# A change to a kernel

A Trainium2 kernel in raw Bass. Each change is traced through the code before it is run; then its result is given, and at the end why.

## The inputs

The reference program's inputs, by name, type and shape:

~~~text
x: float32 [8, 256, 512]
ctx_2048: float32 [8, 256, 512]
L0_xattn_ssm_kernel: float32 [32, 512]
L0_xattn_D: float32 [32]
L0_ffn_w1: float32 [2048, 512]
L0_ffn_b1: float32 [2048]
L0_ffn_w2: float32 [512, 2048]
L0_ffn_b2: float32 [512]
L1_xattn_context_lens: int32 [1]
L1_xattn_Wq: float32 [512, 512]
L1_xattn_bq: float32 [512]
L1_xattn_gq: float32 [512]
L1_xattn_Wk: float32 [512, 512]
L1_xattn_bk: float32 [512]
L1_xattn_gk: float32 [512]
L1_xattn_Wv: float32 [512, 512]
L1_xattn_bv: float32 [512]
L1_xattn_Wk_img: float32 [512, 512]
L1_xattn_bk_img: float32 [512]
L1_xattn_gk_img: float32 [512]
L1_xattn_Wv_img: float32 [512, 512]
L1_xattn_bv_img: float32 [512]
L1_xattn_Wo: float32 [512, 512]
L1_xattn_bo: float32 [512]
L1_ffn_wa: float32 [512, 16]
L1_ffn_rg: float32 [16, 512, 256]
L1_ffn_rgb: float32 [16, 256]
L1_ffn_rw1: float32 [16, 512, 256]
L1_ffn_rb1: float32 [16, 256]
L1_ffn_rw2: float32 [16, 256, 512]
L1_ffn_rb2: float32 [16, 512]
L1_ffn_sg: float32 [2, 512, 256]
L1_ffn_sgb: float32 [2, 256]
L1_ffn_sw1: float32 [2, 512, 256]
L1_ffn_sb1: float32 [2, 256]
L1_ffn_sw2: float32 [2, 256, 512]
L1_ffn_sb2: float32 [2, 512]
~~~

## The kernel

This version passes the check below. Parts that the changes do not touch are left out, as marked.

~~~python
from contextlib import ExitStack, contextmanager
import numpy as np
import concourse.bass as bass
from concourse import mybir
from concourse.alu_op_type import AluOpType as ALU
ACT = mybir.ActivationFunctionType
AX = mybir.AxisListType
F32 = mybir.dt.float32
BF16 = mybir.dt.bfloat16
I32 = mybir.dt.int32
U32 = mybir.dt.uint32
P = 128
B, S, D = 8, 256, 512
TOK = B * S
NT = TOK // P
# ... lines 16 to 29 left out
        self.engine, self.sem, self.start, self.n, self.i, self.per = engine, sem, 0, 0, None, 0
# ... lines 31 to 96 left out
        sem = k.semaphore
# ... lines 98 to 213 left out
        sem = k.semaphore
# ... lines 215 to 423 left out
        sem = k.semaphore
# ... lines 425 to 529 left out
        sem = lambda name: k.semaphore(("f_" + name))
# ... lines 531 to 856 left out
def stage_keys_values(k, ahead, qw, ow, vectors, ks, v_hi, v_lo, x_mean, x_rstd, qs, kb, k_hi, k_lo):
    nc = k.nc
    with ExitStack() as ctx:
# ... lines 860 to 877 left out
        sem = lambda name: k.semaphore(("k_" + name))
# ... lines 879 to 894 left out
        splits = lambda i: sum(1 if is_key(j) else TPB for j in range(1, i + 1))
        stores = lambda i: sum(KEY_INCS for j in range(i % 2, i + 1, 2) if is_key(j))
# ... lines 897 to 951 left out
        def _(act):
            def split_source(i):
# ... lines 954 to 958 left out
                else:
                    if batch(i):
                        act.wait_ge(k_psum, 2 * (ITEMS.index(("q", batch(i) - 1)) + 1))
# ... lines 962 to 1103 left out
        def _(pe):
# ... lines 1105 to 1138 left out
            def turn_x(b):
                for t in range(TPB):
                    pe.wait_ge(xn_ready, b * TPB + t + 1)
                    if b:
                        pe.wait_ge(c_low, splits(ITEMS.index(("q", b - 1)) - 1) + t + 1)
# ... lines 1144 to 1190 left out
        sem = lambda name: k.semaphore(("at_" + name))
        b_loaded, dve_step, maxes_zeroed, stat_done = (sem(n) for n in ("bl", "dve", "mz", "sd"))
        s_psum, max_read, maxes_ready, m_psum, maxT_ready, st_psum, exped, p_high, p_low, o_psum, o_read = (
            sem(n) for n in ("sp", "mr", "mx", "mp", "mt", "stp", "ex", "ph", "pl", "op", "od"))
# ... lines 1195 to 1474 left out
                pe.matmul(psP[1][:, 0:S], k.ones[:, :], diag[:, :, :].rearrange("p t q -> p (t q)"), start=True, stop=True)\
                  .then_inc(r_psum, 1)
            def turn_out(c):
                pe.wait_ge(o_read, (c + 1) * G)
                if c:
                    pe.wait_ge(y_added, c * TPB)
                if queried(c + 3):
                    pe.wait_ge(squared, (nth(c + 3) + 1) * 2 * DC)
                for t in range(TPB):
                    for d in range(DC):
                        last = pe.transpose(psP[t][:, d * P:(d + 1) * P], o[c % 2][:, t, d * P:(d + 1) * P], k.ident[:, :])
                    last.then_inc(ot_psum, 1)
            def project(c, t, h):
                if h == 0:
                    pe.wait_ge(ot_low, c * TPB + t + 1)
                    if c == 0:
                        pe.wait_ge(bias_low, 1)
                    if t and queried(c + 3):
                        pe.wait_ge(normed, (nth(c + 3) + 1) * DC)
                    pe.matmul(psP[t][:, :], ones_b[:, :], bo_parts[:, :], start=True, stop=False)
                for d in (2 * h, 2 * h + 1):
                    last = three_products(pe, psP[t][:, :], [a[:, d, t * P:(t + 1) * P] for a in (o_hi, o_lo)],
                                          [ow[:, s, d, :] for s in range(2)], False, d == DC - 1)
                if h:
                    last.then_inc(y_psum, 1)
            for b, u in STEPS:
                g = b * G + u
                if unit(g):
                    transposed_scores(g)
                if unit(g + 2):
                    scores(g + 2)
                if unit(g + 1):
                    turn_maxes(g + 1)
                if unit(g - 2):
                    values(g - 2)
                if u in (2, 3) and queried(b + 2):
                    turn_x(b, nth(b + 2), u - 2)
                for c in range(B):
                    if (b, u) == turn_step(c):
                        turn_out(c)
                    for t in range(TPB):
                        for h in range(2):
                            if (b, u) == project_step(c, t, h):
                                project(c, t, h)
                if u == 0 and queried(b + 1):
                    spread(b, nth(b + 1))
                if u == 4 and queried(b + 2):
                    q = nth(b + 2)
                    pe.wait_ge(x_low, q * TPB + 2)
                    query_highs(0, range(DC))
                    query_lows(0)
                    if b >= 2:
                        pe.wait_ge(y_added, (b - 1) * TPB)
                    elif q:
                        pe.wait_ge(normed, q * DC)
                    query_highs(1, range(2))
                if u == 5 and queried(b + 2):
                    query_highs(1, range(2, DC))
                    query_lows(1)
                    pe.wait_ge(squared, nth(b + 2) * 2 * DC + 2)
                    query_highs(2, range(DC))
                if u == 6 and queried(b + 2):
                    query_lows(2)
                    pe.wait_ge(squared, nth(b + 2) * 2 * DC + 4)
                    query_highs(3, range(DC))
                    query_lows(3)
                if u == 7 and queried(b + 2):
                    query_sums(g, nth(b + 2))
E_N = 16
SH_N = 2
FE = 256
F2 = FE // P
CHUNK = 256
ST = CHUNK // P
CH = TOK // CHUNK
BLK = 128
NBLK = (2 * TOK + E_N * (BLK - 1)) // BLK
FLOOR = 0.498
OWN_RAW = 3
LENT_RAW = 4
# ... lines 1555 to 1561 stand in the diff
EARLY = [CH - 2, CH - 1] + list(range(CH - 4))
# ... lines 1563 to 1569 stand in the diff
        sb = lambda name, shape, dt: ctx.enter_context(nc.sbuf_tensor(name, shape, dt))
        two = lambda name, shape, dt: [sb(f"{name}{i}", shape, dt) for i in range(2)]
        wa = sb("r_wa", [P, DC, E_N], F32)
        mean, var, tmp, rstd, gain, shift = (sb(f"r_{n}", [P, NT], F32) for n in ("mean", "var", "tmp", "rstd", "gain", "shift"))
        xn, xT = two("r_xn", [P, D], F32), two("r_xT", [P, DC, P], F32)
        rows = [sb(f"r_rows{i}", [P, 2, D], BF16) for i in range(SETS)]
        turned = [kept[q // ST][:, q % ST, :, :].rearrange("p s (c t) -> p s c t", c=DC) for q in range(SETS)]
        ex = sb("r_exp", [P, NT, E_N], F32)
        bias_raw = sb("r_braw", [P, D], F32)
        psX = [ctx.enter_context(nc.psum_tensor(f"ps_rx{i}", [P, D], F32)) for i in range(SETS)]
        psL = ctx.enter_context(nc.psum_tensor("ps_rl", [P, NT * E_N], F32))
        raw = [sb(f"r_raw{i}", [P, 1024], F32) for i in range(6)]
        w_loaded, w_high = [k.semaphore(f"r_w{i}") for i in range(6)], k.semaphore("r_whi")
        rows_high, rows_low = k.semaphore("r_rh"), k.semaphore("r_rl")
        dst = [(sgu, e, m) for e in range(SH_N) for m in range(2)] + [(sd, e, 0) for e in range(SH_N)]
        place = lambda n, s: (dst[n][0][:, s, dst[n][1], dst[n][2], :] if n < 4 else dst[n][0][:, s, dst[n][1], :])
        sem = lambda name: k.semaphore(("r_" + name))
        wa_loaded, dve_step, var_ready, rstd_ready, xn_ready, added, x_psum, xT_ready, x_high, x_low, logits, exped = (
            sem(n) for n in ("wa", "dve", "var", "rstd", "xn", "add", "xp", "xT", "xh", "xl", "log", "ex"))
        bias_zeroed, bias_loaded, bias_high, x_stored, scaled = (sem(n) for n in ("bz", "bl", "bh", "xst", "sca"))
        rows_stored, turned_stored = ([sem(f"{n}{i}") for i in range(SETS)] for n in ("rs", "ts"))
        block = ctx.enter_context(nc.Block())
        chunks = lambda a: a.rearrange("p (c t) -> p c t", c=DC)
        rows_dram = k.scratch["rows"].rearrange("(t p) d -> t p d", p=P)
        mid_dram = k.scratch["mid"].rearrange("(t p) d -> t p d", p=P)
        @block.sync
        def _(sp):
            sp.dma_start(wa[:, :, :], k.ins["L1_ffn_wa"].rearrange("(c p) e -> p c e", p=P)).then_inc(wa_loaded, 16)
            sp.wait_ge(bias_zeroed, 1)
            for at in (0, LO_AT, HI_AT):
                sp.dma_start(bias_raw[at:at + E_N, :], k.ins["L1_ffn_rb2"]).then_inc(bias_loaded, 16)
            for at in (0, LO_AT):
                sp.dma_start(bias_raw[at + E_N:at + E_N + SH_N, :], k.ins["L1_ffn_sb2"]).then_inc(bias_loaded, 16)
            for n in range(6):
                src = k.ins[("L1_ffn_sg", "L1_ffn_sw1")[dst[n][2]] if n < 4 else "L1_ffn_sw2"][dst[n][1], :, :]
                sp.dma_start(raw[n][:, :].rearrange("p (c n) -> p c n", c=D // P if n < 4 else F2),
                             src.rearrange("(c p) n -> p c n", p=P)).then_inc(w_loaded[n], 16)
            for t in range(NT):
                q = t % SETS
                sp.wait_ge(rows_low, t + 1)
                sp.dma_start(rows_dram[t, :, :], rows[q][:, :, :].rearrange("p s d -> p (s d)")).then_inc(rows_stored[q], 16)
                sp.wait_ge(x_low, t + 1)
                sp.dma_start(k.scratch["turned"][t, :, :], turned[q].rearrange("p s c t -> p (s c t)")).then_inc(turned_stored[q], 16)
                sp.wait_ge(added, t + 1)
                sp.dma_start(mid_dram[t, :, :], k.x[:, t, :]).then_inc(x_stored, 16)
            for q in range(SETS):
                sp.wait_ge(rows_stored[q], 16 * NT // SETS)
                sp.wait_ge(turned_stored[q], 16 * NT // SETS)
            sp.wait_ge(x_stored, 16 * NT)
        @block.gpsimd
        def _(pool):
            pool.memset(bias_raw[:, :], 0.0).then_inc(bias_zeroed, 1)
            pool.wait_ge(var_ready, 1)
            for tiles in (slice(0, FRONT), slice(FRONT, NT)):
                pool.tensor_tensor(rstd[:, tiles], var[:, tiles], k.pow_half[:, tiles], ALU.pow).then_inc(rstd_ready, 1)
            for n in range(6):
                pool.wait_ge(w_loaded[n], 16)
                pool.tensor_copy(place(n, 0), raw[n][:, :]).then_inc(w_high, 1)
            k.clear_retired(pool)
        @block.vector
        def _(dve):
            link = Link(dve, dve_step)
            mean_var(link, dve, stats, mean[:, :], var[:, :], tmp[:, :], LN_EPS)
            dve.sem_inc(var_ready, 1)
            def scales(n, tiles):
                dve.wait_ge(rstd_ready, n)
                dve.tensor_scalar(gain[:, tiles], rstd[:, tiles], 1.0, None, ALU.add).then_inc(scaled, 1)
                dve.scalar_tensor_tensor(shift[:, tiles], mean[:, tiles], -1.0, rstd[:, tiles], ALU.mult, ALU.mult).then_inc(scaled, 1)
            def normalise(t):
                if t >= 2:
                    dve.wait_ge(x_psum, t - 1)
                    dve.wait_ge(rows_low, t - 1)
                dve.tensor_scalar(xn[t % 2][:, :], k.x[:, t, :], mean[:, t:t + 1], rstd[:, t:t + 1], ALU.subtract, ALU.mult).then_inc(xn_ready, 1)
            def split(t):
                q = t % SETS
                dve.wait_ge(rows_high, t + 1)
                dve.tensor_tensor(rows[q][:, 1, :], xn[t % 2][:, :], rows[q][:, 0, :], ALU.subtract).then_inc(rows_low, 1)
                dve.wait_ge(x_high, t + 1)
                dve.tensor_tensor(turned[q][:, 1, :, :], chunks(psX[q][:, :]), turned[q][:, 0, :, :], ALU.subtract).then_inc(x_low, 1)
            def weight_lows(n):
# ... lines 1650 to 1680 left out
                    last = pe.matmul(psL[:, t * E_N:(t + 1) * E_N], xT[t % 2][:, c, :], wa[:, c, :], start=(c == 0), stop=(c == DC - 1))
                last.then_inc(logits, 1)
            pe.wait_ge(wa_loaded, 16)
            turn(0)
            turn(1)
            for t in range(NT):
                score(t)
                if t + 2 < NT:
                    turn(t + 2)
        @block.scalar
        def _(act):
            for t in range(NT):
                q = t % SETS
                act.wait_ge(xn_ready, t + 1)
                if t >= SETS:
                    act.wait_ge(rows_stored[q], 16 * (t // SETS))
                act.activation(rows[q][:, 0, :], xn[t % 2][:, :], ACT.Copy).then_inc(rows_high, 1)
                act.wait_ge(x_psum, t + 1)
                if t >= 2:
                    act.wait_ge(logits, t - 1)
                act.activation(xT[t % 2][:, :, :], chunks(psX[q][:, :]), ACT.Copy).then_inc(xT_ready, 1)
                if t >= SETS:
                    act.wait_ge(turned_stored[q], 16 * (t // SETS))
                act.activation(turned[q][:, 0, :, :], chunks(psX[q][:, :]), ACT.Copy).then_inc(x_high, 1)
                if t in (0, FRONT):
                    act.wait_ge(scaled, 2 if t == 0 else 4)
                act.activation(k.x[:, t, :], k.x[:, t, :], ACT.Identity, bias=shift[:, t:t + 1], scale=gain[:, t:t + 1]).then_inc(added, 1)
            act.wait_ge(logits, NT)
            act.activation(ex[:, :, :].rearrange("p t e -> p (t e)"), psL[:, :], ACT.Exp, scale=-1.0).then_inc(exped, 1)
            act.wait_ge(bias_loaded, 16 * 5)
            act.activation(down_bias[:, :], bias_raw[:, :], ACT.Copy).then_inc(bias_high, 1)
def stage_route_and_shared(k, xaff, sgu, sd, down_bias, xT, W, bias_rows, expert, token, target, weight, e_rows, e_yo, fetched, late_shares):
    nc = k.nc
    with ExitStack() as ctx:
        sb = lambda name, shape, dt: ctx.enter_context(nc.sbuf_tensor(name, shape, dt))
        two = lambda name, shape, dt: [sb(f"{name}{i}", shape, dt) for i in range(2)]
        spare = W[:, E_N - 2:E_N, :, :, :].rearrange("p e h c f -> p (e h c f)").bitcast(F32)
        taken = [0]
        def early(width, dt=F32):
            taken[0] += width
            a = spare[:, taken[0] - width:taken[0]]
            return a if dt is F32 else a.bitcast(dt)
        best = early(NT * 8).rearrange("p (t n) -> p t n", t=NT)
        index = early(NT * 8, U32).rearrange("p (t n) -> p t n", t=NT)
        indexf = early(NT * 8).rearrange("p (t n) -> p t n", t=NT)
        iota_e = sb("s_iota_e", [P, E_N], F32)
        table_of = lambda n=NT: early(n * E_N).rearrange("p (t e) -> p t e", e=E_N)
        shares = table_of()
        sharesT = sb("s_sharesT", [P, NT - 4, P], BF16)
        iota_j = sb("s_iota_j", [P, NBLK], F32)
        hot = [table_of() for i in range(2)]
        both = table_of()
        before = sb("s_before", [P, P], F32)
        pos = table_of()
        run = [table_of(NT + 1) for i in range(2)]
        blocks = [sb(f"s_blocks{i}", [P, E_N], F32) for i in range(2)]
        start = sb("s_start", [P, E_N], F32)
        slotf = sb("s_slotf", [P, 2, NT], F32)
        slots = sb("s_slots", [P, 2, NT], U32)
        entries = sb("s_entries", [P, 2, NT, 2], F32)
        table = sb("s_table", [NBLK, BLK, 2], F32)
        wf = two("s_wf", [P, NBLK], F32)
        targetf, wrap = sb("s_targetf", [P, NBLK], F32), sb("s_wrap", [P, NBLK], F32)
        total = sb("s_total", [P, NT], F32)
        warm = sb("s_warm", [P, 1], F32)
        x = sb("s_x", [P, ST, D], F32)
        gf = two("s_gf", [P, F2, CHUNK], F32)
        y_hi, y_lo = sb("s_yhi", [P, SH_N, F2, CHUNK], BF16), sb("s_ylo", [P, SH_N, F2, CHUNK], BF16)
        own_raw = [sb(f"s_raw{i}", [P, DC, FE], F32)[:, :, :] for i in range(OWN_RAW)]
        lent = W[:, E_N - 4:E_N, :, :, :].rearrange("p e h c f -> p (e h c f)").bitcast(F32)
        lent_raw = [lent[:, i * DC * FE:(i + 1) * DC * FE].rearrange("p (c f) -> p c f", c=DC) for i in range(2 * LENT_RAW)]
        LENT_END, SPARE_END = 2 * (E_N - 4), 2 * (E_N - 2)
        def place_of(n):
            if n < LENT_END:
                return n % RAW_N
            if n < SPARE_END:
                return RAW_N + n - LENT_END
            return (n - SPARE_END) % OWN_RAW
        def raw_at(n):
            place = place_of(n)
# ... lines 1761 to 1766 stand in the diff
        psR = ctx.enter_context(nc.psum_tensor("ps_sr", [P, 2, NT * E_N], F32))
        psG = [ctx.enter_context(nc.psum_tensor(f"ps_sg{i}", [P, F2, CHUNK], F32)) for i in range(2)]
        psU = [ctx.enter_context(nc.psum_tensor(f"ps_su{i}", [P, F2, CHUNK], F32)) for i in range(2)]
        psD = [ctx.enter_context(nc.psum_tensor(f"ps_sd{i}", [P, D], F32)) for i in range(ST)]
        psTab = ctx.enter_context(nc.psum_tensor("ps_stab", [P, 2, NBLK], F32))
        sem = lambda name: k.semaphore(("s_" + name))
        consts, both_ready, counted, dve_step, slots_ready, scattered = (sem(n) for n in ("co", "bo", "ct", "dve", "sl", "sc"))
        gu_psum, gelu_done, y_full, y_high, y_low, d_psum, d_added = (
            sem(n) for n in ("gu", "ge", "yf", "yh", "yl", "dp", "da"))
# ... lines 1776 to 1781 stand in the diff
        turned_dram = k.scratch["turned"].rearrange("(i s) p d -> i p s d", s=ST)
        mid_dram = k.scratch["mid"].rearrange("(t p) d -> t p d", p=P)
        table_dram = k.scratch["slots"]
        W_half = lambda n, h: W[:, n // 2, h, :, n % 2 * FE:(n % 2 + 1) * FE]
        rows_loaded, x_stored, late_loaded = fetched
        x_tile = lambda i, s: (x[:, s, :], e_yo[s], e_rows[s].bitcast(F32))[X_PLACE[i]]
        x_uses = lambda i: [n for n in range(i + 1) if X_PLACE[n] == X_PLACE[i]]
        experts_of = lambda i: range(FIRST_E[i], FIRST_E[i + 1])
        shares_of = lambda tile: late_shares[0:K_ROWS, tile - ST * LATE[0], :] if tile // ST in LATE else (
            sharesT[0:K_ROWS, tile if tile < ST * LATE[0] else tile - 2 * ST, :])
        turned_shares = lambda h: psD[h][:, :].bitcast(BF16).rearrange("p (t q) -> p t q", t=NT // 2)
        @block.sync
# ... lines 1794 to 1800 stand in the diff
                src = k.ins[("L1_ffn_rg", "L1_ffn_rw1")[n % 2]][n // 2, :, :].rearrange("(p c) f -> p c f", c=DC)
                sp.dma_start(raw_at(n), src).then_inc(raw_loaded[place_of(n)], 16)
            def load_x(i, s):
                if len(x_uses(i)) > 1:
                    sp.wait_ge(x_stored[s], 16 * (x_uses(i)[-2] + 1))
                sp.dma_start(x_tile(i, s), mid_dram[EARLY[i] * ST + s, :, :]).then_inc(x_loaded[X_PLACE[i]][s], 16)
            def store_x(i, s):
                sp.wait_ge(d_added, i * ST + s + 1)
                if i:
                    sp.wait_ge(x_stored[s], 16 * i)
                sp.dma_start(mid_dram[EARLY[i] * ST + s, :, :], x_tile(i, s)).then_inc(x_stored[s], 16)
            for n in range(RAW_N):
                load_raw(n)
            sp.wait_ge(table_set, 2)
            sp.dma_start(table_dram.rearrange("(j p) w -> j p w", p=BLK), table[:, :, :]).then_inc(table_stored, 16)
            sp.dma_start(bias_rows[0:E_N, 0:FE], k.ins["L1_ffn_rgb"]).then_inc(rows_got, 16)
            sp.dma_start(bias_rows[0:E_N, FE:], k.ins["L1_ffn_rb1"]).then_inc(rows_got, 16)
            for i in range(3):
                for s in range(ST):
                    load_x(i, s)
# ... lines 1821 to 1827 stand in the diff
                        for s in range(ST):
# ... lines 1829 to 1835 stand in the diff
            for s in range(ST):
                store_x(CN - 2, s)
            sp.wait_ge(gu_psum, (CN - 1) * SH_N)
            sp.dma_start(xT[0][:, :, :, :].rearrange("p s h d -> p s (h d)"), turned_dram[LATE[0], :, :, :]).then_inc(late_loaded, 16)
            for s in range(ST):
                sp.wait_ge(x_stored[s], 16 * (CN - 1))
            for s in range(ST):
                store_x(CN - 1, s)
            sp.wait_ge(rows_got, 32)
        @block.gpsimd
        def _(pool):
            pool.iota(iota_e[:, :], [[1, E_N]], base=0, channel_multiplier=0, allow_small_or_imprecise_dtypes=True).then_inc(consts, 1)
            pool.iota(iota_j[:, :], [[1, NBLK]], base=0, channel_multiplier=0, allow_small_or_imprecise_dtypes=True).then_inc(consts, 1)
            for s in range(2):
                pool.iota(entries[:, s, :, 0], [[P, NT]], base=s * TOK, channel_multiplier=1,
                          allow_small_or_imprecise_dtypes=True).then_inc(consts, 1)
            pool.affine_select(out=before[:, :], in_=k.ones[:, :], compare_op=ALU.is_gt, fill=0.0, base=0,
                               pattern=[[1, P]], channel_multiplier=-1).then_inc(consts, 1)
            pool.iota(table[:, :, 0], [[1, BLK]], base=2 * TOK, channel_multiplier=BLK,
                      allow_small_or_imprecise_dtypes=True).then_inc(table_set, 1)
            pool.memset(table[:, :, 1], 0.0).then_inc(table_set, 1)
            pool.memset(cols[:, :, :], 0.0).then_inc(cols_set, 1)
            pool.wait_ge(cols_set, 1)
            for at in (E_N, LO_AT + E_N):
                pool.memset(cols[:, :, at:at + SH_N], 1.0).then_inc(cols_set, 1)
            def gate_lows(e):
                pool.wait_ge(raw_high, 2 * e + 1)
                pool.tensor_tensor(W_half(2 * e, 1), raw_at(2 * e), W_half(2 * e, 0), ALU.subtract).then_inc(gate_low, 1)
            def scatter(n):
# ... lines 1865 to 1883 stand in the diff
        @block.vector
        def _(dve):
            link = Link(dve, dve_step)
            def gate(i, e):
                dve.wait_ge(gelu_done, i * SH_N + (e + 1))
                for f in range(F2):
                    last = dve.scalar_tensor_tensor(gf[e][:, f, :], psU[e][:, f, :],
                                                    k.vectors[:, ROWS["sb1"] + 2 * e + f:ROWS["sb1"] + 2 * e + f + 1],
                                                    gf[e][:, f, :], ALU.add, ALU.mult)
                last.then_inc(y_full, 1)
            def low_part(i, e):
                dve.wait_ge(y_high, i * SH_N + (e + 1))
                dve.tensor_tensor(y_lo[:, e, :, :], gf[e][:, :, :], y_hi[:, e, :, :], ALU.subtract).then_inc(y_low, 1)
            def hidden(i, e):
# ... lines 1898 to 1903 stand in the diff
            def add_sums(i):
                for s in range(ST):
                    dve.wait_ge(d_psum, i * ST + (s + 1))
                    dve.wait_ge(x_loaded[X_PLACE[i]][s], 16 * len(x_uses(i)))
                    dve.tensor_tensor(x_tile(i, s), x_tile(i, s), psD[s][:, :], ALU.add).then_inc(d_added, 1)
            for t in range(NT):
                link(dve.max(best[:, t, :], xaff[:, t, :]), wait=False)
            dve.wait_ge(dve_step, NT)
            for t in range(NT):
                link(dve.max_index(index[:, t, :], best[:, t, :], xaff[:, t, :]), wait=False)
            dve.wait_ge(dve_step, 2 * NT)
            link(dve.tensor_copy(indexf[:, :, :], index[:, :, :]))
            dve.wait_ge(consts, 5)
            for s in range(2):
                link(dve.tensor_tensor(hot[s][:, :, :], iota_e[:, :].unsqueeze(1).broadcast_to([P, NT, E_N]),
                                       indexf[:, :, s:s + 1].broadcast_to([P, NT, E_N]), ALU.is_equal))
            dve.tensor_tensor(both[:, :, :], hot[0][:, :, :], hot[1][:, :, :], ALU.add).then_inc(both_ready, 1)
            link(dve.tensor_tensor(total[:, :], best[:, :, 0], best[:, :, 1], ALU.add))
            link(dve.reciprocal(total[:, :], total[:, :]))
            for s in range(2):
                link(dve.tensor_tensor(entries[:, s, :, 1], best[:, :, s], total[:, :], ALU.mult))
            spread = lambda n: entries[:, n, :, 1].unsqueeze(2).broadcast_to([P, NT, E_N])
            link(dve.tensor_tensor(shares[:, :, :], hot[0][:, :, :], spread(0), ALU.mult), wait=False)
            link(dve.tensor_tensor(pos[:, :, :], hot[1][:, :, :], spread(1), ALU.mult))
            link(dve.tensor_tensor(shares[:, :, :], shares[:, :, :], pos[:, :, :], ALU.add))
            dve.wait_ge(cols_set, 3)
            link(dve.tensor_copy(cols[:, :, 0:E_N], shares[:, :, :]))
            link(dve.tensor_copy(cols[:, :, LO_AT:LO_AT + E_N], cols[:, :, 0:E_N]), wait=False)
            dve.tensor_tensor(cols[:, :, HI_AT:HI_AT + E_N], shares[:, :, :], cols[:, :, 0:E_N], ALU.subtract).then_inc(cols_ready, 1)
            dve.wait_ge(dve_step, link.at())
            hidden(0, 0)
            dve.wait_ge(counted, 1)
            link(dve.memset(run[0][:, 0:1, :], 0.0))
            link(dve.tensor_copy(run[0][:, 1:, :], psR[:, 1, :].rearrange("p (t e) -> p t e", e=E_N)))
            a, step = 0, 1
            while step <= NT:
                link(dve.tensor_tensor(run[1 - a][:, step:, :], run[a][:, step:, :], run[a][:, 0:NT + 1 - step, :], ALU.add))
                link(dve.tensor_copy(run[1 - a][:, 0:step, :], run[a][:, 0:step, :]))
                a, step = 1 - a, 2 * step
            link(dve.tensor_scalar(blocks[0][:, :], run[a][:, NT, :], 1.0 / BLK, (BLK - 1.0) / BLK - FLOOR, ALU.mult, ALU.add))
            link(dve.tensor_scalar(blocks[0][:, :], blocks[0][:, :], ROUND, ROUND, ALU.add, ALU.subtract))
            link(dve.tensor_copy(start[:, :], blocks[0][:, :]))
            hidden(0, 1)
            b, step = 0, 1
            while step < E_N:
                link(dve.tensor_tensor(blocks[1 - b][:, step:], blocks[b][:, step:], blocks[b][:, 0:E_N - step], ALU.add))
                link(dve.tensor_copy(blocks[1 - b][:, 0:step], blocks[b][:, 0:step]))
                b, step = 1 - b, 2 * step
            link(dve.tensor_tensor(start[:, :], blocks[b][:, :], start[:, :], ALU.subtract))
            link(dve.tensor_tensor(pos[:, :, :], psR[:, 0, :].rearrange("p (t e) -> p t e", e=E_N), run[a][:, 0:NT, :], ALU.add))
            link(dve.tensor_scalar(blocks[b][:, :], start[:, :], float(BLK), None, ALU.mult))
            link(dve.tensor_tensor(pos[:, :, :], pos[:, :, :], blocks[b][:, :].unsqueeze(1).broadcast_to([P, NT, E_N]), ALU.add))
            for s in range(2):
                link(dve.tensor_tensor(both[:, :, :], pos[:, :, :], hot[s][:, :, :], ALU.mult))
                link(dve.tensor_reduce(slotf[:, s, :], both[:, :, :], AX.X, ALU.add))
            dve.tensor_copy(slots[:, :, :], slotf[:, :, :]).then_inc(slots_ready, 1)
            up_lows(0)
            up_lows(1)
            def block_tables():
                dve.wait_ge(table_turned, 1)
                link(dve.tensor_copy(targetf[:, :], psTab[:, 0, :]))
                link(dve.tensor_copy(weight[:, :], psTab[:, 1, :]), wait=False)
                link(dve.tensor_copy(target[:, :], targetf[:, :]), wait=False)
                link(dve.tensor_scalar(wrap[:, :], targetf[:, :], float(TOK), float(TOK), ALU.is_ge, ALU.mult))
                link(dve.tensor_tensor(targetf[:, :], targetf[:, :], wrap[:, :], ALU.subtract))
                link(dve.tensor_scalar(targetf[:, :], targetf[:, :], float(TOK - 1), None, ALU.min))
                dve.tensor_copy(token[:, :], targetf[:, :]).then_inc(token_ready, 1)
            for i in range(1, CN):
                gate(i, 0)
                if i > 1:
                    for e in experts_of(i - 1)[1:]:
                        up_lows(e)
                low_part(i, 0)
                add_sums(i - 1)
                if i == CN - 1:
                    block_tables()
                gate(i, 1)
                up_lows(FIRST_E[i])
                low_part(i, 1)
                if i == 1:
                    link(dve.memset(wf[0][:, :], -1.0))
                    for e in range(E_N):
                        link(dve.scalar_tensor_tensor(wf[1 - e % 2][:, :], iota_j[:, :], start[:, e:e + 1], wf[e % 2][:, :],
                                                      ALU.is_ge, ALU.add))
                    link(dve.tensor_copy(expert[:, :], wf[0][:, :]))
            for e in experts_of(CN - 1)[1:]:
                up_lows(e)
            add_sums(CN - 1)
        @block.scalar
        def _(act):
            def load_xT(i):
                act.dma_start(xT[i % 2][:, :, :, :].rearrange("p s h d -> p s (h d)"), turned_dram[EARLY[i], :, :, :]).then_inc(xT_loaded[i % 2], 16)
            def keep_shares():
                act.wait_ge(cols_turned, 2)
                act.activation(sharesT[0:K_ROWS, 0:NT // 2, :], turned_shares(0)[0:K_ROWS, :, :], ACT.Copy).then_inc(shares_ready, 1)
                act.activation(late_shares[0:K_ROWS, :, :], turned_shares(1)[0:K_ROWS, 0:2 * ST, :], ACT.Copy).then_inc(shares_ready, 1)
                act.activation(sharesT[0:K_ROWS, NT // 2:, :], turned_shares(1)[0:K_ROWS, 2 * ST:, :], ACT.Copy).then_inc(shares_ready, 1)
            act.activation(warm[:, :], k.small[:, 2:3], ACT.Gelu)
# ... lines 2002 to 2008 stand in the diff
                quarter = lambda n: halves[len(halves) * n // 4:len(halves) * (n + 1) // 4]
                for e in range(SH_N):
                    act.wait_ge(gu_psum, i * SH_N + (e + 1))
                    if i:
                        act.wait_ge(y_low, (i - 1) * SH_N + (e + 1))
                    for f in range(F2):
                        last = act.activation(gf[e][:, f, :], psG[e][:, f, :], ACT.Gelu,
                                              bias=k.vectors[:, ROWS["sgb"] + 2 * e + f:ROWS["sgb"] + 2 * e + f + 1])
                    last.then_inc(gelu_done, 1)
                    if e == SH_N - 1 and i + 2 < CN:
                        load_xT(i + 2)
                    for n in quarter(2 * e):
                        raw_highs(n)
                    if i == 0 and e == 1:
                        keep_shares()
                    act.wait_ge(y_full, i * SH_N + (e + 1))
                    if i:
                        act.wait_ge(d_psum, i * ST)
                    act.activation(y_hi[:, e, :, :], gf[e][:, :, :], ACT.Copy).then_inc(y_high, 1)
                    for n in quarter(2 * e + 1):
                        raw_highs(n)
        @block.tensor
        def _(pe):
            def up(i, p, e):
                for ps, m in ((psG, 0), (psU, 1)):
                    if m and i == CN - 1 and e == SH_N - 1:
                        turn_table()
                    for f in range(F2):
                        for c in range(DC):
                            col = c * FE + f * P
                            last = three_products(pe, ps[e][:, f, :], [sgu[:, s, e, m, col:col + P] for s in range(2)],
                                                  [xT[p][:, :, h, c * P:(c + 1) * P] for h in range(2)], c == 0, c == DC - 1)
                last.then_inc(gu_psum, 1)
            def down(i):
                for s in range(ST):
                    if i:
                        pe.wait_ge(d_added, i * ST + (s - 1))
                    else:
                        pe.wait_ge(shares_ready, 3)
                    pe.matmul(psD[s][:, :], shares_of(EARLY[i] * ST + s), down_bias[0:K_ROWS, :], start=True, stop=False)
                for e in range(SH_N):
                    pe.wait_ge(y_low, i * SH_N + (e + 1))
                    for s in range(ST):
                        for f in range(F2):
                            last = three_products(pe, psD[s][:, :], [a[:, e, f, s * P:(s + 1) * P] for a in (y_hi, y_lo)],
                                                  [sd[:, h, e, f * D:(f + 1) * D] for h in range(2)],
                                                  False, e == SH_N - 1 and f == F2 - 1)
                        if e == SH_N - 1:
                            last.then_inc(d_psum, 1)
            def turn_shares():
                pe.wait_ge(cols_ready, 1)
                for t in range(NT):
                    last = pe.transpose(turned_shares(t // (NT // 2))[0:K_ROWS, t % (NT // 2), :], cols[:, t, :], k.ident_b[:, :])
                    if t % (NT // 2) == NT // 2 - 1:
                        last.then_inc(cols_turned, 1)
            def turn_table():
                pe.wait_ge(table_loaded, 16)
                for w in range(2):
                    last = pe.transpose(psTab[:, w, :], table[:, :, w], k.ident[0:NBLK, 0:NBLK])
                last.then_inc(table_turned, 1)
            up(0, 0, 0)
            pe.wait_ge(both_ready, 1)
            flat = both[:, :, :].rearrange("p t e -> p (t e)")
            pe.matmul(psR[:, 0, :], before[:, :], flat, start=True, stop=True)
            pe.matmul(psR[:, 1, :], k.ones[:, :], flat, start=True, stop=True).then_inc(counted, 1)
            up(0, 0, 1)
            turn_shares()
            for i in range(1, CN):
                if i >= 2:
                    pe.wait_ge(xT_loaded[i % 2], 16 * (i // 2))
                pe.wait_ge(y_full, i * SH_N - 1)
                up(i, i % 2, 0)
                down(i - 1)
                pe.wait_ge(y_full, i * SH_N)
                up(i, i % 2, 1)
            down(CN - 1)
def stage_experts(k, out, sgu, sd, down_bias, shares, late_xT, late_loaded, W, bias_rows, expert, token, target, weight, rows, yo, fetched, stored):
    nc = k.nc
    with ExitStack() as ctx:
        sb = lambda name, shape, dt: ctx.enter_context(nc.sbuf_tensor(name, shape, dt))
# ... lines 2089 to 2101 left out
        sem = lambda name: k.semaphore(("e_" + name))
        rows_loaded, x_stored, _ = fetched
# ... lines 2104 to 2147 left out
        def _(sp):
# ... lines 2149 to 2153 left out
            for i in range(2):
                sp.wait_ge(x_stored[i], 16 * CN)
# ... lines 2156 to 2170 left out
        def _(act):
            def out_rows(j):
# ... lines 2173 to 2175 left out
                else:
                    act.wait_ge(x_stored[j], 16 * CN)
# ... lines 2178 to 2393 left out
def build(nc, ins, out, scratch):
    with ExitStack() as ctx:
# ... lines 2396 to 2434 left out
        with ExitStack() as moe:
# ... lines 2436 to 2445 left out
            lasting = lambda name: moe.enter_context(nc.semaphore(name))
            rows_loaded, x_stored, stored = ([lasting(f"e_{n}{i}") for i in range(2)] for n in ("rl", "xs", "st"))
            fetched = (rows_loaded, x_stored, lasting("e_late"))
            with ExitStack() as routed:
                with ExitStack() as shared:
# ... lines 2451 to 2456 left out
                    W = routed.enter_context(nc.sbuf_tensor("expert_weights", [P, E_N, 2, DC, 2 * FE], BF16, side="right"))
# ... lines 2458 to 2491 left out
~~~

## The check

Each version is built for the chip and then run in the instruction-level simulator with its race detector on. The run must end, and the outputs must be finite and agree with the reference within bounds. A version can fail by a data race, a semaphore race, a deadlock, NaN or inf, wrong values, a read of memory that it has not written, or a refusal by the build. The simulator fills memory that was never written with NaN and refuses most reads of bytes that still belong to an earlier tile.

## Change 1, to the kernel above

~~~diff
--- before.py
+++ after.py
@@ -1555,7 +1555,7 @@
 RAW_N = OWN_RAW + LENT_RAW
 SETS = 4
 LO_AT = 32
-X_PLACE = (0, 1, 2, 0, 2, 1)
+X_PLACE = (0, 1, 2, 2, 0, 1)
 HI_AT = 64
 FRONT = 4
 K_ROWS = 96
@@ -1563,7 +1563,8 @@
 LATE = [CH - 4, CH - 3]
 CN = len(EARLY)
 LOADS = [range(7, 10), range(10, 14), range(14, 20), range(20, 26), range(26, 30), range(30, 32)]
-FIRST_E = [i * E_N // CN for i in range(CN + 1)]
+FIRST_E = [0, 3, 5, 8, 11, 13, 16]
+VECTOR_GATES = (3, 5, 7, 9)
 def stage_router(k, stats, xaff, sgu, sd, down_bias, kept):
     nc = k.nc
     with ExitStack() as ctx:
@@ -1761,6 +1762,13 @@
             return own_raw[place] if place < OWN_RAW else lent_raw[place - OWN_RAW]
         def occupant(n):
             return max((m for m in range(n) if place_of(m) == place_of(n)), default=None)
+        def low_made(n):
+            e = n // 2
+            if n % 2:
+                return up_low, e + 1
+            if e in VECTOR_GATES:
+                return vector_gate_low, VECTOR_GATES.index(e) + 1
+            return gate_low, sum(1 for m in range(e + 1) if m not in VECTOR_GATES)
         def turns_at(n):
             return sum(1 for m in range(n + 1) if place_of(m) == place_of(n))
         cols = early(NT * K_ROWS // 2, BF16).rearrange("p (t c) -> p t c", t=NT)
@@ -1776,6 +1784,7 @@
         table_set, table_stored, table_loaded, table_turned = (sem(n) for n in ("tse", "tst", "tl", "tt"))
         cols_set, cols_ready, cols_turned, shares_ready, token_ready, rows_got = (sem(n) for n in ("cs", "cr", "ctn", "shr", "tok", "brow"))
         raw_loaded, raw_high, gate_low, up_low = [sem(f"rl{i}") for i in range(RAW_N + LENT_RAW)], sem("rh"), sem("gl"), sem("ul")
+        vector_gate_low = sem("vgl")
         xT_loaded = [sem(f"xtl{i}") for i in range(2)]
         x_loaded = [[sem(f"xl{i}{s}") for s in range(ST)] for i in range(max(X_PLACE) + 1)]
         block = ctx.enter_context(nc.Block())
@@ -1794,7 +1803,7 @@
         def _(sp):
             def load_raw(n):
                 if occupant(n) is not None:
-                    sp.wait_ge((gate_low, up_low)[occupant(n) % 2], occupant(n) // 2 + 1)
+                    sp.wait_ge(*low_made(occupant(n)))
                 if n == LENT_END:
                     sp.wait_ge(slots_ready, 1)
                     sp.wait_ge(cols_turned, 2)
@@ -1821,7 +1830,7 @@
             for i in range(CN):
                 if i in (3, 5):
                     for s in range(ST):
-                        load_x(i, s)
+                        load_x({3: 4, 5: 5}[i], s)
                 for n in LOADS[i]:
                     load_raw(n)
                     if n == LOADS[i][0] and i >= 2:
@@ -1829,7 +1838,7 @@
                             store_x(i - 2, s)
                 if i == 4:
                     for s in range(ST):
-                        load_x(i, s)
+                        load_x(3, s)
                 if i == CN - 2:
                     sp.wait_ge(scattered, 16 * 2 * NT)
                     sp.dma_start(table[:, :, :], table_dram.rearrange("(j p) w -> j p w", p=BLK)).then_inc(table_loaded, 16)
@@ -1865,19 +1874,19 @@
                 s, t = n // NT, n % NT
                 pool.indirect_dma_start(out=table_dram, out_offset=bass.IndirectOffsetOnAxis(ap=slots[:, s, t:t + 1], axis=0),
                                         in_=entries[:, s, t, :], in_offset=None).then_inc(scattered, 16)
-            gate_lows(0)
-            gate_lows(1)
+            for e in range(3):
+                gate_lows(e)
             pool.wait_ge(table_stored, 16)
             pool.wait_ge(slots_ready, 1)
-            for e in range(2, E_N):
-                for n in range((e - 2) * 4, min((e - 1) * 4, 2 * NT)):
+            for e in range(3, E_N):
+                for n in range((e - 3) * 4, min((e - 2) * 4, 2 * NT)):
                     scatter(n)
-                if e < E_N - 1:
+                if e < E_N - 1 and e not in VECTOR_GATES:
                     gate_lows(e)
             pool.wait_ge(scattered, 16 * 2 * NT)
             pool.wait_ge(token_ready, 1)
             for j in range(2):
-                pool.wait_ge(x_stored[j], 16 * (CN - 1))
+                pool.wait_ge(x_stored[j], 16 * (CN - 2))
                 pool.indirect_dma_start(out=e_rows[j], out_offset=None, in_=k.scratch["rows"],
                                         in_offset=bass.IndirectOffsetOnAxis(ap=token[:, j:j + 1], axis=0)).then_inc(rows_loaded[j], 16)
             gate_lows(E_N - 1)
@@ -1898,6 +1907,9 @@
                 gate(i, e)
                 low_part(i, e)
             def up_lows(e):
+                if e in VECTOR_GATES:
+                    dve.wait_ge(raw_high, 2 * e + 1)
+                    dve.tensor_tensor(W_half(2 * e, 1), raw_at(2 * e), W_half(2 * e, 0), ALU.subtract).then_inc(vector_gate_low, 1)
                 dve.wait_ge(raw_high, 2 * e + 2)
                 dve.tensor_tensor(W_half(2 * e + 1, 1), raw_at(2 * e + 1), W_half(2 * e + 1, 0), ALU.subtract)\
                    .then_inc(up_low, 1)
@@ -2002,7 +2014,7 @@
             def raw_highs(n):
                 act.wait_ge(raw_loaded[place_of(n)], 16 * turns_at(n))
                 for m in (n - 4, n - 3) if n >= SPARE_END else range(LENT_END - RAW_N, LENT_END - OWN_RAW) if n == LENT_END else ():
-                    act.wait_ge((gate_low, up_low)[m % 2], m // 2 + 1)
+                    act.wait_ge(*low_made(m))
                 act.activation(W_half(n, 0), raw_at(n), ACT.Copy).then_inc(raw_high, 1)
             for i in range(CN):
                 halves = range(2 * FIRST_E[i], 2 * FIRST_E[i + 1])
~~~

### Trace

**Step 1. The hunks in order.**
- `X_PLACE` becomes (0,1,2,2,0,1): chunk 3 moves to place 2 (`e_rows`), chunk 4 to place 0 (`x`).
- `FIRST_E` goes from [0,2,5,8,10,13,16] to [0,3,5,8,11,13,16]. `VECTOR_GATES` = (3,5,7,9) is new.
- `low_made(n)` maps a raw half to its low-part semaphore and count.
- `vector_gate_low` is a new semaphore.
- `load_raw` waits on `low_made(occupant(n))`.
- SP loads x chunk 4 at i=3, chunk 5 at i=5 and chunk 3 at i=4.
- Pool does gates 0 to 2 first, shifts the scatters by one expert and skips the vector gates. Its gather wait drops to `16 * (CN - 2)`.
- DVE `up_lows(e)` also makes gate lows for the four vector gates.
- `raw_highs` waits on `low_made(m)`.

**Step 2. Constants.** NT=16, DC=4, CN=6, RAW_N=7, LENT_END=24, SPARE_END=28. Places: n%7 below 24; 24 to 27 use 7 to 10; 28, 29, 30, 31 use 0, 1, 2, 0. Lent places 3 to 10 cover W experts 12 to 15, two per expert.

**Step 3. New operands.** The new DVE `tensor_tensor` reads `raw_at(2 * e)` (F32) and `W_half(2 * e, 0)` (BF16) and writes `W_half(2 * e, 1)`, all in SBUF on 128 partitions. It has the same form as the up subtraction next to it, so it is legal. Its inputs are covered by `dve.wait_ge(raw_high, 2 * e + 1)`, since ACT makes the highs in n order.

**Step 4. Gate counts.** Pool increments `gate_low` for 0,1,2,4,6,8,10,11,12,13,14,15. `low_made(22)` has e=11, and the non-vector experts up to 11 number 8, which is the eighth Pool increment. The vector gates 3,5,7,9 come in that order, so index + 1 matches. Gate counting is consistent.

**Step 5. Up counts.** `low_made` returns `up_low, e + 1` for odd n, which assumes `up_lows` runs for every expert from 0. The calls on DVE are:
- before the loop: `up_lows(0)`, `up_lows(1)`;
- i=1: `up_lows(FIRST_E[1])` = 3. The loop over `experts_of(i - 1)[1:]` is guarded by `if i > 1`;
- i=2: `experts_of(1)[1:]` = [4], then 5;
- i=3: 6, 7, then 8;
- i=4: 9, 10, then 11;
- i=5: 12, then 13;
- after the loop: 14, 15.

With the old table i=1 gave 2. With the new one, expert 2 belongs to `experts_of(0)` and nothing calls `up_lows(2)`. The DVE body is printed in full around these calls, and no hunk adds one. So `up_low` stands at e, not e+1, after `up_lows(e)` for every e ≥ 3, and the low half of expert 2's up weights is never written.

**Step 6. Does the short count merely delay SP, or does it block it?** Early trips:
- n=7: occupant 0, gate_low ≥ 1. n=8: up_low ≥ 1. n=9: gate_low ≥ 2. n=10: up_low ≥ 2. All met.
- n=12: occupant 5, up_low ≥ 3. Met by `up_lows(3)` at DVE i=1, which needs raws 6 and 7, already issued.
- n=14: occupant 7, up_low ≥ 4. Met by `up_lows(4)` at i=2; it needs raw 9, whose high ACT makes at i=1.
- n=16: ≥ 5, by `up_lows(5)`. n=18: ≥ 6, by `up_lows(6)` at i=3, before ACT needs raw 18 in quarter 1 of halves 16 to 21.
- n=20: ≥ 7, by `up_lows(7)`. n=22: occupant 15, ≥ 8, by `up_lows(8)` late in i=3.
- n=23: occupant 16, gate_low ≥ 6, by Pool gate 8. n=24 and 25 need `slots_ready` and `cols_turned`, both long reached.

Up to here each wait is met one expert late, without a cycle.

**Step 7. LOADS[4] = 26..29.** Loads 26 and 27 have no earlier occupant. After 26, SP issues `store_x(2, s)`, and `add_sums(2)` ran at DVE i=3. Load 28 goes to place 0, where the latest occupant is 21, so e=10 and `low_made(21)` gives up_low ≥ 11. The increments by then are 0,1,3,4,5,6,7,8,9,10, which is ten. The eleventh is `up_lows(11)`.

**Step 8. Where is `up_lows(11)` on DVE?** The order at i=4 is `gate(4, 0)`, `up_lows(9)`, `up_lows(10)`, `low_part(4, 0)`, `add_sums(3)`, `gate(4, 1)`, `up_lows(11)`. `add_sums(3)` contains `dve.wait_ge(x_loaded[X_PLACE[i]][s], 16 * len(x_uses(i)))`. X_PLACE[3]=2 and x_uses(3)=[2,3], so it needs x_loaded[2][s] ≥ 32. Chunk 2 gave 16. The other 16 come from `load_x(3, s)`, which SP issues at i=4 after all of LOADS[4], hence behind load 28.

The cycle is: SP at load 28 waits for `up_lows(11)`. DVE cannot reach it until `add_sums(3)` gets x chunk 3, and that load sits behind load 28 on SP. Nobody else increments `up_low` or `x_loaded[2]`. Had expert 2 been handled, `up_lows(10)` would have made 11 and opened the wait.

**Step 9. Could another schedule avoid it?** Both waits are in program order on one instruction stream each, so timing does not matter.

**Step 10. Remaining places.**
- `load_x(4)` waits x_stored ≥ 16, from `store_x(0)` issued at i=2. `load_x(3)` waits ≥ 48, from `store_x(2)`. `load_x(5)` waits ≥ 32. All precede on SP.
- The Pool gather into `e_rows` waits x_stored ≥ 64, i.e. chunk 3's store, the last use of place 2.
- The `raw_highs(24)` waits on m=17..20 need up_low ≥ 9 and ≥ 10, vector gate ≥ 4 and gate_low ≥ 7. Each is reachable at i=4.
- Moved scatters: e=3..10 cover 0 to 31, all 32, matching `16 * 2 * NT`.
- A lower `up_low` only strengthens waits, so no overwrite race follows from it.

**Step 11. Weighing.** Two faults share one cause. The unwritten low half of expert 2 would be met only in the later experts stage. The SP and DVE cycle in the shared stage comes before it and holds on every schedule. The forecast is that the run stops with SP at load 28 and DVE at `add_sums(3)`.

Verdict before the run: it deadlocks (chance of passing: 2 in 100).

### Result

The version deadlocked.

~~~text
DeadlockException: Deadlock detected!
simulate(): machine quiescent with 43 timeline(s) still parked — deadlock:
  core 0 I-11496: parked on SemWait { wait: SyncWait { sync_type: semaphore, id: 103, ant_name: Some("s_ul"), wait_mode: sem_ge_imm, wait_value: Some(11), wait_reg: None }, receive_overhead_ns: 0 }
  core 0 I-11666: parked on SemWait { wait: SyncWait { sync_type: semaphore, id: 105, ant_name: Some("s_rh"), wait_mode: sem_ge_imm, wait_value: Some(27), wait_reg: None }, receive_overhead_ns: 35 }
  core 0 I-11937: parked on SemWait { wait: SyncWait { sync_type: semaphore, id: 214, ant_name: Some("s_xl20"), wait_mode: sem_ge_imm, wait_value: Some(32), wait_reg: None }, receive_overhead_ns: 7 }
  core 0 I-12119: parked on SemWait { wait: SyncWait { sync_type: semaphore, id: 131, ant_name: Some("s_yf"), wait_mode: sem_ge_imm, wait_value: Some(10), wait_reg: None }, receive_overhead_ns: 4 }
  core 0 I-12841: parked on SemWait { wait: SyncWait { sync_type: semaphore, id: 127, ant_name: Some("s_da"), wait_mode: sem_ge_imm, wait_value: Some(7), wait_reg: None }, receive_overhead_ns: 29 }
[cut]
~~~

## Trying a fix

Steps 5 and 8 found it: `s_ul` at 11 is SP's load 28, and `s_xl20` at 32 is DVE's `add_sums(3)`. `FIRST_E[1] = 3` left the two literal `up_lows` calls short of `experts_of(0)`; expert 2 needs its call there. The message is cut.

~~~diff
--- before.py
+++ after.py
@@ -1970,6 +1970,6 @@
                 link(dve.tensor_reduce(slotf[:, s, :], both[:, :, :], AX.X, ALU.add))
             dve.tensor_copy(slots[:, :, :], slotf[:, :, :]).then_inc(slots_ready, 1)
-            up_lows(0)
-            up_lows(1)
+            for e in experts_of(0):
+                up_lows(e)
             def block_tables():
                 dve.wait_ge(table_turned, 1)
~~~

`up_lows(10)` now brings `up_low` to 11 before `add_sums(3)`, so load 28 and then `load_x(3)` can go. The added call waits for `raw_high` 6; ACT reaches raws 4 and 5 in its last quarter at i=0, after `y_full` 2, which `hidden(0, 1)` supplies earlier. Later raw and x waits recount without a cycle. No space is added; remaining risk lies in unprinted expert-stage lines and races the stop hid. Chance of passing: 88 in 100.

The patched version passed the check.

The run confirms the cure in the simulator: every `up_low` count is reached and expert 2's low half is now written. It was not run on a chip. No wait was loosened and no part of the change is given up, but DVE now makes expert 2's up lows before its chunk loop. A call at i=1, after `gate(1, 0)`, would also serve (not run). The gather's lower wait was never tested alone.

## Why change 1 failed

The rule comes from the code: every wait on `up_low` counts one increment for each expert from 0, in order, so, with the calls inside the DVE loop as they stand, the calls before it must cover all of `experts_of(0)`. Before the change they did: `FIRST_E` began 0, 2, so the literal calls for experts 0 and 1 were right.

A chip would hang too: the waits follow from program order and counts alone.

The trace in hindsight. Steps 5, 7 and 8 decided it, and the first run's message bears them out.

Step 6 overstates: "each wait is met one expert late". The waits of loads 7 to 10 need only `up_low` 1 and 2 or gate counts, and load 23 needs `gate_low` 6; none of these is late.

The trace did not test `raw_highs(28)`, a further block from the same missing increment. It waits for `up_low` 13, and `up_lows(12)` would have made 12. `up_lows(13)` comes after `gate(5, 1)`, which waits for a Gelu that ACT issues only after `raw_highs(28)`. So moving `load_x(3, s)` ahead of load 28 would not have cured it alone (not run).

The second fault, expert 2's unwritten low half, was not reached in the failing run; the patched version writes that half. That the experts stage reads it rests on left-out lines.

To carry over. When a table that assigns work to loop trips changes, list every index the calls before, inside and after the loop now cover, and recount each semaphore whose wait value assumes one increment per index.
